# Two-layer compressed interaction network, summed over the embedding dimension

A Trainium2 kernel in raw Bass, and a series of changes to it. Each change is traced through the code, then its result is given.

The kernel first builds a coefficient table `c0`: the tensor engine multiplies `u_list` by `w1`, the scalar engine copies the results to `d0`, SP transfers rearrange them into `c0`, and the vector engine adds the mixed terms. It then walks 256 pairs of batch elements in 32 units of 8, with GpSimd copies and vector products filling a four-slot ring at `prod0`. For each group of four pairs, `sums` contracts products with fields over the 64 dimensions into two PSUM banks, and the scalar engine moves them to `s0[n % 2]`. Per batch of 32 pairs, `weigh` multiplies `s0` by the tables, `gather` supplies the transposed rows at `t2_0`, and `stage`, `take_out` and `store` write the output. Explicit semaphores order all of this, chiefly `filled`, `emptied`, `t2_moved`, `batch_done` and `out_ready`.

## The reference

~~~python
import numpy as np
import jax
import jax.numpy as jnp
def _softmax(x, axis=-1):
    return jax.nn.softmax(x, axis=axis)
def _gelu(x):
    return jax.nn.gelu(x, approximate=True)
def _silu(x):
    return jax.nn.silu(x)
def _sigmoid(x):
    return jax.nn.sigmoid(x)
def _layernorm(x, axis=-1, eps=1e-05):
    m = jnp.mean(x, axis=axis, keepdims=True)
    v = jnp.var(x, axis=axis, keepdims=True)
    return (x - m) / jnp.sqrt(v + eps)
def _scatter_add(tgt, idx, src, axis=0):
    return tgt.at[idx].add(src)
def _segment_sum(src, seg, n):
    return jax.ops.segment_sum(src, seg, n)
kernel_name = 'mk_rec_standalone_d1_rec_r8_6adf0b'
def setup_inputs(seed: int=0):
    np.random.seed(seed)
    _w = jnp.asarray
    def _rec_inputs():
        import jax
        import jax.numpy as jnp
        _rk = jax.random.key(seed)
        r_x = -0.000611745 + 1.00059 * jax.random.normal(jax.random.fold_in(_rk, 1), (512, 39, 64), jnp.float32)
        return r_x
    r_x = _rec_inputs()
    def _L0_rec_setup():
        import jax, jax.numpy as jnp
        import numpy as np
        B, M, D = (1024, 39, 64)
        H1, H2 = (128, 128)
        def _cin_forward(x, Ws):
            x0 = x
            h = x
            outs = []
            for W in Ws:
                h = jnp.einsum('bid,bjd,ijh->bhd', x0, h, W)
                outs.append(h)
            out = jnp.concatenate(outs, axis=1)
            return out.sum(axis=-1)
        key = jax.random.key(seed)
        kx, k0, k1 = jax.random.split(key, 3)
        x = jax.random.normal(kx, (B, M, D), dtype=jnp.float32)
        W0 = jax.random.uniform(k0, (M, M, H1), minval=-0.05, maxval=0.05, dtype=jnp.float32)
        W1 = jax.random.uniform(k1, (M, H1, H2), minval=-0.05, maxval=0.05, dtype=jnp.float32)
        return {'x': x, 'W0': W0, 'W1': W1}
    _L0_rec_all = _L0_rec_setup()
    _L0_rec_in = {k: v for k, v in _L0_rec_all.items() if k in ('W0', 'W1')}
    del _L0_rec_all
    return {'r_x': r_x, 'L0_rec_W0': _L0_rec_in['W0'], 'L0_rec_W1': _L0_rec_in['W1']}
def reference(r_x, L0_rec_W0, L0_rec_W1):
    import jax
    import jax.numpy as jnp
    def _L0_rec_ref(x, W0, W1):
        import jax, jax.numpy as jnp
        import numpy as np
        B, M, D = (1024, 39, 64)
        H1, H2 = (128, 128)
        def _cin_forward(x, Ws):
            x0 = x
            h = x
            outs = []
            for W in Ws:
                h = jnp.einsum('bid,bjd,ijh->bhd', x0, h, W)
                outs.append(h)
            out = jnp.concatenate(outs, axis=1)
            return out.sum(axis=-1)
        return _cin_forward(x, (W0, W1))
    y = _L0_rec_ref(r_x, L0_rec_W0, L0_rec_W1)
    return y
_drawn_inputs = setup_inputs
def setup_inputs(seed=0):
    import zlib
    import numpy as np
    out = dict(_drawn_inputs(seed))
    spreads = {}
    factors = {}
    for name, (base, spread) in spreads.items():
        noise = np.random.default_rng([zlib.crc32(name.encode()), seed]).standard_normal(out[name].shape)
        drawn = base * np.exp(spread * noise) if base else spread * noise
        out[name] = jnp.asarray(drawn.astype(out[name].dtype))
    for name, factor in factors.items():
        out[name] = (out[name] * factor).astype(out[name].dtype)
    return out
~~~

## The kernel

This version passes the check below.

~~~python
from contextlib import ExitStack
import concourse.bass as bass
from concourse import mybir
F32 = mybir.dt.float32
ALU = mybir.AluOpType
ONE = 20
PLACES = 40
H0 = list(range(20))
H1 = list(range(21, 40))
N0 = list(range(8))
P0 = list(range(8, 20))
P1 = list(range(21, 32))
N1 = list(range(32, 40))
ROWS = 32
ROW0 = (8, 0)
LIST = 230
SLOTS = 115
X_MAIN = 9
X_N1 = 58
X_N0 = 68
X_WORDS = 78
X_PLACES = list(range(11, 20)) + list(range(40)) + list(range(21, 30)) + N1 + [32, 33] + N0 + [0, 1]
COPY0, COPY1 = 9, 11
def lists():
    first = [(32 + i, 32 + (i + k) % 8) for k in (0, 2) for i in range(8)] + [(32 + i, 36 + i) for i in range(4)]
    first += [(i, (i - 9 + k) % 20) for i in range(20) for k in range(10)] + [(10 + i, i) for i in range(10)]
    main = [[(21 + i, 21 + (i + k) % 19) for k in range(10)] for i in range(19)]
    second = [(21 + i, ONE) for i in range(COPY0)] + [(i, (i + k) % 8) for k in (0, 2) for i in range(8)]
    second += sum(main[:9], [])
    second += [(29 + i, ONE) for i in range(COPY1)] + [(i, i + 4) for i in range(4)] + sum(main[9:], [])
    assert len(first) == len(second) == LIST
    return first, second
def is_extra(which, pair):
    return pair[0] in (N0 if which else N1)
def v_tables():
    names = [("A0", l) for l in H0] + [("AN", l) for l in H0] + [("AX", l) for l in N1]
    names += [("B0", l) for l in H1] + [("BN", l) for l in H1] + [("BX", l) for l in N0] + [("ZERO", 0)]
    return {name: i for i, name in enumerate(names)}
def terms(which, pair):
    table = v_tables()
    a, b = pair
    if b == ONE:
        return [(table["ZERO", 0], 0)]
    both = [(a, b)] if a == b else [(a, b), (b, a)]
    if is_extra(which, pair):
        return [(table["BX" if which else "AX", l], m) for l, m in both]
    kept = P1 if which else P0
    return [(table["AB"[which] + ("0" if m in kept else "N"), l], m) for l, m in both]
V_ROWS = len(v_tables())
def cin_kernel(nc: bass.Bass, x: bass.AP, u_list: bass.AP, w1: bass.AP, v_first: bass.AP, v_second: bass.AP,
               w0_t2: bass.AP, c1_x: bass.AP, out: bass.AP):
    P, ALL_PAIRS, _ = x.shape
    HID = w1.shape[2]
    HALF = P // 2
    PAIRS = 32
    UNIT = 8
    GROUP = 4
    B = 2 * PAIRS
    BATCHES = ALL_PAIRS // PAIRS
    BATCH_UNITS = PAIRS // UNIT
    UNITS = ALL_PAIRS // UNIT
    GROUPS = ALL_PAIRS // GROUP
    BATCH_GROUPS = PAIRS // GROUP
    BANK = 512
    PROD_RING = 4
    X_RING = 6
    PROD = UNIT * 2 * LIST
    XU = UNIT * X_WORDS
    WORDS = 53120
    DIRECT_BANKS = 8
    IN_BANK = BANK // HID
    MIXED = (SLOTS + IN_BANK - 1) // IN_BANK
    CROSS = COPY1
    ctx = ExitStack()
    with ctx:
        def sem(name):
            return ctx.enter_context(nc.semaphore(name))
        arena = ctx.enter_context(nc.sbuf_tensor("arena", [P, WORDS], F32))
        psum = ctx.enter_context(nc.psum_tensor("psum", [P, 8 * BANK], F32))
        used = [0]
        def take(words):
            at = used[0]
            used[0] += words
            assert used[0] <= WORDS
            return at
        def view(start, *dims, rows=(0, P)):
            return bass.AP(arena, rows[0] * WORDS + start, [[WORDS, rows[1] - rows[0]]] + [[s, n] for s, n in dims])
        def bank_view(start, *dims, rows=(0, P)):
            return bass.AP(psum, rows[0] * 8 * BANK + start,
                           [[8 * BANK, rows[1] - rows[0]]] + [[s, n] for s, n in dims])
        c0 = take(SLOTS * HID)
        s0 = [take(SLOTS * B) for _ in range(2)]
        prod0 = take(PROD_RING * PROD)
        x0 = take(X_RING * XU)
        w0_t2_0 = take(4 * HID)
        c1_x0 = take(CROSS * HID)
        t2_0 = take(2 * 4 * B)
        stage0 = take(2 * HID)
        out_sb0 = take(2 * HID)
        D_WORDS = ROWS * HID
        d0 = [prod0, prod0 + D_WORDS, prod0 + 2 * D_WORDS, s0[0]]
        w0_t2_second0 = prod0 + 3 * D_WORDS
        c1_x_second0 = w0_t2_second0 + 4 * HID
        assert c1_x_second0 + CROSS * HID <= x0
        v0 = t2_0
        assert v0 + V_ROWS * ROWS <= WORDS
        v_second0 = s0[0] + D_WORDS
        assert v_second0 + V_ROWS * ROWS <= s0[1]
        w1_0 = s0[1]
        u0 = w1_0 + PLACES * HID
        u_raw0 = u0 + 2 * LIST
        assert u_raw0 + 4 * LIST <= prod0
        c_zeroed = sem("c_zeroed")
        u_loaded = [sem(f"u_loaded{i}") for i in range(2)]
        u_ready = sem("u_ready")
        w1_loaded = [sem(f"w1_loaded{i}") for i in range(4)]
        v_loaded = sem("v_loaded")
        v_ready = sem("v_ready")
        out1_loaded = sem("out1_loaded")
        out1_ready = sem("out1_ready")
        direct_filled = sem("direct_filled")
        direct_copied = sem("direct_copied")
        c_landed = sem("c_landed")
        mixed_filled = sem("mixed_filled")
        c_added = sem("c_added")
        x_loaded = [sem(f"x_loaded{i}") for i in range(X_RING)]
        prod_ready = sem("prod_ready")
        copies_ready = sem("copies_ready")
        filled = sem("filled")
        emptied = sem("emptied")
        t2_moved = [sem(f"t2_moved{i}") for i in range(2)]
        batch_done = sem("batch_done")
        staged = sem("staged")
        out_ready = sem("out_ready")
        out_stored = sem("out_stored")
        W1_PIECES = [(0, 8), (8, 16), (16, 28), (28, 40)]
        DIRECT = [(g, which, q) for g in range(PLACES // 4) for which in range(2) for q in range(2)
                  if 4 * g >= ROW0[which] and 4 * g + 4 <= ROW0[which] + ROWS]
        def direct_slots(g, which, q):
            extra = g < 2 if which else g >= 8
            if which:
                return (COPY0 if extra else COPY0 + 16) if q == 0 else (COPY1 if extra else COPY1 + 4)
            return 20 if q == 0 and not extra else 0
        ZEROED = COPY0 + 16
        C_LANDED = 16 * 4 * len(DIRECT)
        FIRST_LIST, SECOND_LIST = lists()
        PAIR_OF = [FIRST_LIST[:SLOTS], SECOND_LIST[:SLOTS], FIRST_LIST[SLOTS:], SECOND_LIST[SLOTS:]]
        def mixed_bank(k):
            return k if k < 8 else k % 4
        COUPLES = [4, 6, 0]
        def couple(g):
            return g % 2 if g < BATCH_GROUPS else g % 3
        def last_user(g):
            earlier = [e for e in range(g) if couple(e) == couple(g)]
            return earlier[-1] if earlier else None
        SUMS_BEHIND = {16: 0, 20: 1, 24: 2, 28: 3}
        PRODUCTS_BEHIND = {7: 0, 10: 1, 13: 2, 16: 3}
        block = ctx.enter_context(nc.Block())
        @block.gpsimd
        def _(pool):
            nc.gpsimd.memset(view(c0, (1, ZEROED * HID)), 0.0).then_inc(c_zeroed, 1)
            for u in range(UNITS):
                x, to = x0 + u % X_RING * XU, prod0 + u % PROD_RING * PROD + LIST
                pool.wait_ge(x_loaded[u % X_RING], 16 * (u // X_RING + 1))
                if u < PROD_RING:
                    pool.wait_ge(c_landed, C_LANDED)
                    pool.wait_ge(out1_ready, 2)
                else:
                    pool.wait_ge(filled, 2 * (u - PROD_RING + 1))
                T, TO = (X_WORDS, UNIT), (2 * LIST, UNIT)
                nc.gpsimd.tensor_copy(view(to, TO, (1, COPY0)), view(x + X_MAIN + 21, T, (1, COPY0)))
                nc.gpsimd.tensor_copy(view(to + SLOTS, TO, (1, COPY1)), view(x + X_MAIN + 29, T, (1, COPY1)))\
                    .then_inc(copies_ready, 1)
        @block.sync
        def _(sp):
            def load_x(u):
                sp.dma_start(view(x0 + u % X_RING * XU, (X_WORDS, UNIT), (1, X_WORDS)),
                             x[:, u * UNIT:(u + 1) * UNIT, :]).then_inc(x_loaded[u % X_RING], 16)
            def load_u(which):
                sp.dma_start(view(u_raw0 + 2 * which * LIST, (1, 2 * LIST)), u_list[which]).then_inc(u_loaded[which], 16)
            def load_w1(i):
                f0, f1 = W1_PIECES[i]
                sp.dma_start(view(w1_0 + f0 * HID, (HID, f1 - f0), (1, HID)), w1[:, f0:f1, :])\
                    .then_inc(w1_loaded[i], 16)
            load_u(1)
            load_w1(0)
            load_u(0)
            for i in range(1, len(W1_PIECES)):
                load_w1(i)
            sp.dma_start(view(v0, (1, V_ROWS * ROWS)), v_first).then_inc(v_loaded, 16)
            sp.dma_start(view(v_second0, (1, V_ROWS * ROWS)), v_second).then_inc(v_loaded, 16)
            sp.wait_ge(c_zeroed, 1)
            for i, (g, which, q) in enumerate(DIRECT):
                sp.wait_ge(direct_copied, i + 1)
                j = direct_slots(g, which, q)
                c = 2 * q + which
                row = ROWS * c + 4 * g - ROW0[which]
                for f in range(4):
                    sp.dma_start(view(c0 + j * HID, (HID, SLOTS - j), (1, HID), rows=(row + f, row + f + 1)),
                                 view(d0[c] + (4 * g - ROW0[which] + f) * HID, (1, HID), rows=(j, SLOTS)))\
                        .then_inc(c_landed, 16)
                if i == 8:
                    sp.dma_start(view(w0_t2_0, (1, 4 * HID)), w0_t2[0]).then_inc(out1_loaded, 16)
                    sp.dma_start(view(w0_t2_second0, (1, 4 * HID)), w0_t2[1]).then_inc(out1_loaded, 16)
                    sp.dma_start(view(c1_x0, (1, CROSS * HID)), c1_x[0]).then_inc(out1_loaded, 16)
                    sp.dma_start(view(c1_x_second0, (1, CROSS * HID)), c1_x[1]).then_inc(out1_loaded, 16)
            for u in range(X_RING):
                load_x(u)
            def gather(n):
                sp.wait_ge(emptied, BATCH_GROUPS * (n + 1))
                if n == 0:
                    sp.wait_ge(c_added, MIXED)
                if n >= 2:
                    sp.wait_ge(batch_done, n - 1)
                for c in range(4):
                    row = ROWS * c + ONE - ROW0[c % 2]
                    sp.dma_start(view(t2_0 + (4 * (n % 2) + c) * B, (1, B), rows=(0, SLOTS)),
                                 view(s0[n % 2], (B, SLOTS), (1, B), rows=(row, row + 1))).then_inc(t2_moved[n % 2], 16)
            def store(n):
                sp.wait_ge(out_ready, n + 1)
                sp.dma_start(out[n * B:(n + 1) * B, :], view(out_sb0, (1, 2 * HID), rows=(0, HALF)))\
                    .then_inc(out_stored, 16)
            for u in range(UNITS):
                if u + X_RING < UNITS:
                    sp.wait_ge(filled, 2 * (u + 1))
                    load_x(u + X_RING)
                n, turn = divmod(u, BATCH_UNITS)
                if turn == BATCH_UNITS - 1:
                    gather(n)
                if turn == 1 and n >= 2:
                    store(n - 2)
            for n in range(BATCHES - 2, BATCHES):
                store(n)
            sp.wait_ge(out_stored, 16 * BATCHES)
        @block.vector
        def _(dve):
            add = nc.vector.tensor_tensor
            mult = nc.vector.tensor_tensor
            for which in (1, 0):
                raw = u_raw0 + 2 * which * LIST
                dve.wait_ge(u_loaded[which], 16)
                add(view(u0 + which * LIST, (1, LIST)), view(raw, (1, LIST)), view(raw + LIST, (1, LIST)), ALU.add)\
                    .then_inc(u_ready, 1)
            dve.wait_ge(v_loaded, 32)
            v = view(v0, (1, V_ROWS * ROWS))
            add(v, v, view(v_second0, (1, V_ROWS * ROWS)), ALU.add).then_inc(v_ready, 1)
            dve.wait_ge(out1_loaded, 64)
            for at, second, words in ((w0_t2_0, w0_t2_second0, 4 * HID), (c1_x0, c1_x_second0, CROSS * HID)):
                w = view(at, (1, words))
                add(w, w, view(second, (1, words)), ALU.add).then_inc(out1_ready, 1)
            def products(u):
                x, to = x0 + u % X_RING * XU, prod0 + u % PROD_RING * PROD
                dve.wait_ge(x_loaded[u % X_RING], 16 * (u // X_RING + 1))
                if u >= PROD_RING:
                    dve.wait_ge(filled, 2 * (u - PROD_RING + 1))
                T, TO = (X_WORDS, UNIT), (2 * LIST, UNIT)
                second = to + LIST
                main, half = x + X_MAIN, x + X_MAIN + 21
                mult(view(to + 20, TO, (10, 20), (1, 10)), view(main, T, (1, 20), (0, 10)),
                     view(x, T, (1, 20), (1, 10)), ALU.mult)
                mult(view(to + 220, TO, (1, 10)), view(main + 10, T, (1, 10)), view(main, T, (1, 10)), ALU.mult)
                mult(view(to, TO, (8, 2), (1, 8)), view(x + X_N1, T, (0, 2), (1, 8)), view(x + X_N1, T, (2, 2), (1, 8)),
                     ALU.mult)
                mult(view(second + 9, TO, (8, 2), (1, 8)), view(x + X_N0, T, (0, 2), (1, 8)),
                     view(x + X_N0, T, (2, 2), (1, 8)), ALU.mult)
                mult(view(to + 16, TO, (LIST + 110, 2), (1, 4)), view(x + X_N1, T, (X_N0 - X_N1, 2), (1, 4)),
                     view(x + X_N1 + 4, T, (X_N0 - X_N1, 2), (1, 4)), ALU.mult)
                mult(view(second + 25, TO, (10, 9), (1, 10)), view(half, T, (1, 9), (0, 10)),
                     view(half, T, (1, 9), (1, 10)), ALU.mult)
                mult(view(second + 130, TO, (10, 10), (1, 10)), view(half + 9, T, (1, 10), (0, 10)),
                     view(half + 9, T, (1, 10), (1, 10)), ALU.mult).then_inc(prod_ready, 1)
            def take_out(n):
                dve.wait_ge(staged, n + 1)
                if n >= 1:
                    dve.wait_ge(out_stored, 16 * n)
                add(view(out_sb0, (1, 2 * HID), rows=(0, HALF)),
                    bank_view((2 + n % 2) * BANK, (1, 2 * HID), rows=(0, HALF)),
                    view(stage0, (1, 2 * HID), rows=(0, HALF)), ALU.add).then_inc(out_ready, 1)
            dve.wait_ge(c_landed, C_LANDED)
            for k in range(MIXED):
                words = min(IN_BANK, SLOTS - IN_BANK * k) * HID
                c = view(c0 + k * BANK, (1, words))
                dve.wait_ge(mixed_filled, k + 1)
                add(c, c, bank_view(mixed_bank(k) * BANK, (1, words)), ALU.add).then_inc(c_added, 1)
                if k in PRODUCTS_BEHIND:
                    products(PRODUCTS_BEHIND[k])
            for u in range(BATCH_UNITS, UNITS):
                n, turn = divmod(u, BATCH_UNITS)
                if turn == 2 and n >= 2:
                    take_out(n - 2)
                products(u)
            for n in range(BATCHES - 2, BATCHES):
                take_out(n)
        @block.scalar
        def _(act):
            for i, (g, which, q) in enumerate(DIRECT):
                act.wait_ge(direct_filled, i + 1)
                nc.scalar.copy(view(d0[2 * q + which] + (4 * g - ROW0[which]) * HID, (1, 4 * HID), rows=(0, SLOTS)),
                               bank_view(i % DIRECT_BANKS * BANK, (1, 4 * HID), rows=(0, SLOTS)))\
                    .then_inc(direct_copied, 1)
            def stage(n):
                act.wait_ge(batch_done, n + 1)
                if n >= 1:
                    act.wait_ge(out_ready, n)
                nc.scalar.copy(view(stage0, (1, 2 * HID), rows=(0, HALF)),
                               bank_view((2 + n % 2) * BANK, (1, 2 * HID), rows=(HALF, P))).then_inc(staged, 1)
            act.wait_ge(c_landed, C_LANDED)
            act.wait_ge(v_ready, 1)
            for g in range(GROUPS):
                n, in_batch = divmod(g, BATCH_GROUPS)
                at = COUPLES[couple(g)] * BANK
                act.wait_ge(filled, g + 1)
                nc.scalar.copy(view(s0[n % 2] + 8 * in_batch, (1, 2), (B, SLOTS), (2, GROUP)),
                               bank_view(at, (BANK, 2), (GROUP, SLOTS), (1, GROUP))).then_inc(emptied, 1)
                if in_batch == 2 and n >= 2:
                    stage(n - 2)
            for n in range(BATCHES - 2, BATCHES):
                stage(n)
        @block.tensor
        def _(pe):
            for i, (g, which, q) in enumerate(DIRECT):
                for piece, (f0, _) in enumerate(W1_PIECES):
                    if 4 * g == f0 and (i == 0 or DIRECT[i - 1][0] != g):
                        pe.wait_ge(w1_loaded[piece], 16)
                if i == 0:
                    pe.wait_ge(u_ready, 1)
                if which == 0:
                    pe.wait_ge(u_ready, 2)
                if i >= DIRECT_BANKS:
                    pe.wait_ge(direct_copied, i - DIRECT_BANKS + 1)
                nc.tensor.matmul(bank_view(i % DIRECT_BANKS * BANK, (1, 4 * HID), rows=(0, SLOTS)),
                                 view(u0 + which * LIST + q * SLOTS, (1, SLOTS)),
                                 view(w1_0 + 4 * g * HID, (1, 4 * HID)), start=True, stop=True).then_inc(direct_filled, 1)
            def mixed(k):
                bank = mixed_bank(k)
                if k < 8:
                    pe.wait_ge(direct_copied, len(DIRECT) - DIRECT_BANKS + k + 1)
                else:
                    pe.wait_ge(c_added, k - 8 + 1 if k < 12 else k - 4 + 1)
                first = [True] * 4
                for j in range(IN_BANK * k, min(IN_BANK * k + IN_BANK, SLOTS)):
                    of = [terms(c % 2, PAIR_OF[c][j]) for c in range(4)]
                    for t in range(2):
                        for c in range(4):
                            if t >= len(of[c]):
                                continue
                            row, m = of[c][t]
                            done = nc.tensor.matmul(
                                bank_view(bank * BANK + j % IN_BANK * HID, (1, HID), rows=(ROWS * c, ROWS * c + ROWS)),
                                view(v0 + row * ROWS, (1, ROWS)), view(w1_0 + m * HID, (1, HID)),
                                start=first[c], stop=True, skip_group_check=True)
                            first[c] = False
                done.then_inc(mixed_filled, 1)
            def sums(g):
                u, turn = divmod(g, 2)
                before = last_user(g)
                if before is not None:
                    pe.wait_ge(emptied, before + 1)
                else:
                    pe.wait_ge(c_added, COUPLES[couple(g)] + 2 if g < BATCH_GROUPS else MIXED)
                if turn == 0:
                    pe.wait_ge(prod_ready, u + 1)
                    pe.wait_ge(copies_ready, u + 1)
                for m in range(GROUP):
                    pair = GROUP * turn + m
                    for r in range(2):
                        rows = (HALF * r, HALF * r + HALF)
                        for c in range(4):
                            which, q = c % 2, c // 2
                            done = nc.tensor.matmul(
                                bank_view((COUPLES[couple(g)] + r) * BANK + m, (GROUP, SLOTS),
                                          rows=(ROWS * c, ROWS * c + ROWS)),
                                view(x0 + u % X_RING * XU + pair * X_WORDS + X_MAIN + ROW0[which], (1, ROWS), rows=rows),
                                view(prod0 + u % PROD_RING * PROD + pair * 2 * LIST + which * LIST + q * SLOTS, (1, SLOTS),
                                     rows=rows), start=True, stop=True)
                done.then_inc(filled, 1)
            def weigh(n, turn):
                at = (2 + n % 2) * BANK
                if turn == 0:
                    pe.wait_ge(emptied, BATCH_GROUPS * (n + 1))
                    if n == 0:
                        pe.wait_ge(c_added, MIXED)
                    if n >= 2:
                        pe.wait_ge(out_ready, n - 1)
                each = -(-SLOTS // BATCH_UNITS)
                for j in range(each * turn, min(each * turn + each, SLOTS)):
                    side = j % 2
                    rows = (HALF * side, HALF * side + HALF)
                    sums_of = view(s0[n % 2] + j * B, (1, B))
                    nc.tensor.matmul(bank_view(at + HID, (1, HID), rows=rows), sums_of, view(c0 + j * HID, (1, HID)),
                                     start=j < 2, stop=True, skip_group_check=True)
                if turn < BATCH_UNITS - 1:
                    return
                if n == 0:
                    pe.wait_ge(out1_ready, 2)
                for j in range(CROSS):
                    side = j % 2
                    nc.tensor.matmul(bank_view(at, (1, HID), rows=(HALF * side, HALF * side + HALF)),
                                     view(s0[n % 2] + j * B, (1, B)), view(c1_x0 + j * HID, (1, HID)),
                                     start=False, stop=True, skip_group_check=True)
                pe.wait_ge(t2_moved[n % 2], 64 * (n // 2 + 1))
                for c in range(4):
                    side = 1 - c % 2
                    done = nc.tensor.matmul(bank_view(at, (1, HID), rows=(HALF * side, HALF * side + HALF)),
                                            view(t2_0 + (4 * (n % 2) + c) * B, (1, B), rows=(0, SLOTS)),
                                            view(w0_t2_0 + c * HID, (1, HID), rows=(0, SLOTS)),
                                            start=False, stop=True, skip_group_check=True)
                done.then_inc(batch_done, 1)
            pe.wait_ge(v_ready, 1)
            for k in range(MIXED):
                mixed(k)
                if k in SUMS_BEHIND:
                    sums(2 * SUMS_BEHIND[k])
                    sums(2 * SUMS_BEHIND[k] + 1)
            for u in range(BATCH_UNITS, UNITS):
                n, turn = divmod(u, BATCH_UNITS)
                sums(2 * u)
                sums(2 * u + 1)
                weigh(n - 1, turn)
            for turn in range(BATCH_UNITS):
                weigh(BATCHES - 1, turn)
def kernel(r_x, L0_rec_W0, L0_rec_W1):
    import numpy as _np
    import concourse.bacc as _bacc
    from concourse import mybir as _mybir
    from concourse.bass_utils import run_bass_kernel_spmd as _run
    x, w0, w1 = (_np.asarray(a) for a in (r_x, L0_rec_W0, L0_rec_W1))
    batch, fields, dim = x.shape
    hid = w0.shape[2]
    f32 = _np.float32
    def field(place):
        return place if place < ONE else place - 1
    by_row = x.reshape(batch // 2, 2, fields, dim).transpose(1, 3, 0, 2).reshape(2 * dim, batch // 2, fields)
    places = _np.ones((2 * dim, batch // 2, PLACES), f32)
    for p in H0 + H1:
        places[:, :, p] = by_row[:, :, field(p)]
    w1_places = _np.zeros((hid, PLACES, w1.shape[2]), f32)
    for p in H0 + H1:
        w1_places[:, p] = w1[field(p)]
    both = lists()
    u_list = _np.zeros((2, hid, 2, LIST), f32)
    w0_t2 = _np.zeros((2, 2 * dim, 4, hid), f32)
    for which in range(2):
        for i, (a, b) in enumerate(both[which]):
            if b == ONE:
                continue
            q, j = divmod(i, SLOTS)
            u_list[which, :, 0, i] = w0[field(a), field(b)]
            if a != b:
                u_list[which, :, 1, i] = w0[field(b), field(a)]
            if not is_extra(which, (a, b)):
                w0_t2[0, j, 2 * q + which] = w0[field(a), field(b)]
                if a != b:
                    w0_t2[1, j, 2 * q + which] = w0[field(b), field(a)]
    c1_x = _np.zeros((2, 128, COPY1, hid), f32)
    for q, first, slots in ((0, 21, range(COPY0)), (1, 29, range(1, COPY1))):
        for j in slots:
            for c in H0:
                c1_x[0, ROWS * (2 * q + 1) + c, j] = w0[field(first + j), field(c)]
                c1_x[1, ROWS * (2 * q + 1) + c, j] = w0[field(c), field(first + j)]
    v = _np.zeros((2, hid, V_ROWS, ROWS), f32)
    for (name, l), row in v_tables().items():
        if name == "ZERO":
            continue
        which = "AB".index(name[0])
        own, far, near, kept = (H1, H0, N0, P1) if which else (H0, H1, N1, P0)
        for r in range(ROWS):
            c = r + ROW0[which]
            if c == ONE:
                continue
            if name[1] == "X":
                full, single = c in near and (c - l) % 2 == 1, False
            elif c in far:
                full, single = True, False
            else:
                full = name[1] == "N" and c in kept and (l not in kept or c > l)
                single = name[1] == "N" and c == l
            if full or single:
                v[0, :, row, r] = w0[field(l), field(c)]
            if full:
                v[1, :, row, r] = w0[field(c), field(l)]
    laid_out = (("x", places[:, :, X_PLACES]), ("u_list", u_list.reshape(2, hid, -1)), ("w1", w1_places),
                ("v_first", v[0].reshape(hid, -1)), ("v_second", v[1].reshape(hid, -1)),
                ("w0_t2", w0_t2.reshape(2, 128, -1)), ("c1_x", c1_x.reshape(2, 128, -1)))
    nc = _bacc.Bacc("TRN2", target_bir_lowering=False, num_devices=1)
    arrays, args = {}, []
    for name, a in laid_out:
        a = _np.ascontiguousarray(a)
        arrays[f"in_{name}"] = a
        args.append(nc.dram_tensor(f"in_{name}", a.shape, _mybir.dt.from_np(a.dtype), kind="ExternalInput").ap())
    out_shape = (batch, w0.shape[2] + w1.shape[2])
    args.append(nc.dram_tensor("out", out_shape, _mybir.dt.float32, kind="ExternalOutput").ap())
    cin_kernel(nc, *args)
    r = _run(nc, [arrays], core_ids=[0])
    return r.results[0]["out"]
~~~

## The check

Each version is built for the chip and then run in the instruction-level simulator with its race detector on. The run must end, and the outputs must be finite and agree with the reference within bounds. A version can fail by a data race (a PSUM bank conflict among them), a semaphore race, a deadlock, NaN or inf, wrong values, a read of memory that it has not written, or a refusal by the build. The simulator fills memory that was never written with NaN and refuses most reads of bytes that still belong to an earlier tile.

## Change 1, to the kernel above

~~~diff
--- before.py
+++ after.py
@@ -304,16 +304,16 @@
                     act.wait_ge(out_ready, n)
                 nc.scalar.copy(view(stage0, (1, 2 * HID), rows=(0, HALF)),
                                bank_view((2 + n % 2) * BANK, (1, 2 * HID), rows=(HALF, P))).then_inc(staged, 1)
-            act.wait_ge(c_landed, C_LANDED)
             act.wait_ge(v_ready, 1)
+            act.wait_ge(out1_ready, 2)
             for g in range(GROUPS):
                 n, in_batch = divmod(g, BATCH_GROUPS)
                 at = COUPLES[couple(g)] * BANK
+                if in_batch == 0 and n >= 2:
+                    stage(n - 2)
                 act.wait_ge(filled, g + 1)
                 nc.scalar.copy(view(s0[n % 2] + 8 * in_batch, (1, 2), (B, SLOTS), (2, GROUP)),
                                bank_view(at, (BANK, 2), (GROUP, SLOTS), (1, GROUP))).then_inc(emptied, 1)
-                if in_batch == 2 and n >= 2:
-                    stage(n - 2)
             for n in range(BATCHES - 2, BATCHES):
                 stage(n)
         @block.tensor
~~~

In the scalar block, the change replaces the wait on `c_landed` with one on `out1_ready` and runs `stage(n - 2)` before a batch's first copy instead of after its third. Two things are to be checked: whether the DMA reads of `d0[3]` are ordered before the first copy writes `s0[0]`, and whether the `batch_done` and `out_ready` counts `stage(n - 2)` awaits can arrive without that batch's copies.

The last entry of `d0` is `s0[0]`, so the transfers with `q` and `which` both 1 read words that the first scalar copy overwrites. `DIRECT` has 32 entries of four transfers, so `C_LANDED` is 16 * 4 * 32 = 2048. The vector engine keeps `dve.wait_ge(c_landed, C_LANDED)` ahead of its first `c_added`. `sums(0)` waits for `c_added` at `COUPLES[0] + 2`, which is 6, and the first copy waits for `filled` at 1, which `sums(0)` supplies. All 128 transfers have therefore landed before `s0[0]` is rewritten.

Before copy 8n, `stage(n - 2)` needs `batch_done` at n-1, given by `weigh(n - 2, 3)`. The tensor engine issues that after `sums(8n - 1)` and before `sums(8n)`. `sums(8n - 1)` asks for `emptied` at 8n-3, and `gather(n - 2)` asks for 8n-8; 8n copies already stand ahead.

From n = 3, `out_ready` at n-2 comes from `take_out(n - 3)`. That needs `stage(n - 3)`, run before copy 8n-8, and, from n = 4, `store(n - 4)`. No copy of batch n is needed, so no wait closes a circle.

Verdict: it passes the check.

Result: the version passed the check.

## Change 2, to the kernel above

~~~diff
--- before.py
+++ after.py
@@ -310,14 +310,22 @@
                 n, in_batch = divmod(g, BATCH_GROUPS)
                 at = COUPLES[couple(g)] * BANK
                 act.wait_ge(filled, g + 1)
-                nc.scalar.copy(view(s0[n % 2] + 8 * in_batch, (1, 2), (B, SLOTS), (2, GROUP)),
-                               bank_view(at, (BANK, 2), (GROUP, SLOTS), (1, GROUP))).then_inc(emptied, 1)
+                for odd in range(2):
+                    for q in range(2):
+                        done = nc.scalar.copy(
+                            view(s0[n % 2] + 8 * in_batch + 2 * odd, (1, 2), (B, SLOTS), (4, 2),
+                                 rows=(HALF * q, HALF * q + HALF)),
+                            bank_view(at + 2 * SLOTS * q, (BANK, 2), (2, SLOTS), (1, 2),
+                                      rows=(HALF * odd, HALF * odd + HALF)))
+                done.then_inc(emptied, 1)
                 if in_batch == 2 and n >= 2:
                     stage(n - 2)
             for n in range(BATCHES - 2, BATCHES):
                 stage(n)
         @block.tensor
         def _(pe):
+            for which in (1, 0):
+                pass
             for i, (g, which, q) in enumerate(DIRECT):
                 for piece, (f0, _) in enumerate(W1_PIECES):
                     if 4 * g == f0 and (i == 0 or DIRECT[i - 1][0] != g):
~~~

The change splits the scalar engine's copy of each group into four half-partition copies and adds an empty loop to the tensor block, leaving `sums` as printed. Two things are to be checked: whether the `psum` partitions and columns each copy reads hold the sums its `s0` destination is meant to receive, and whether the single `emptied` increment on the last copy covers all four.

`sums` writes item 115 * q + j of list `which` for pair m at partitions 32 * (2 * q + which) onward, column 4 * j + m. The upper 64 partitions thus hold the second half of each list, and four adjacent columns hold the four pairs of one slot.

The copy for (`odd`, `q`) reads partitions from 64 * odd at column 230 * q + 2 * j + m with m below 2, and writes partitions from 64 * q at slot j, pair 2 * m + odd. With `odd` and `q` both 0, j = 1 and m = 0, it reads column 2, the sum of slot 0 for pair 2, and stores it as slot 1 for pair 0. With `odd` 1 and `q` 0, items 115 onward go to the rows of items 0 to 114. A column fits its destination only at slot 0, pair 0 of the lower half and slot 114, pair 3 of the upper half.

`emptied` does hold: it sits on the last copy of an in-order queue, once per group. Columns 0 to 459 were all written, so the values are finite. `gather` then moves misplaced sums, `weigh` applies the slots' coefficients to sums of other slots and pairs, and the output is wrong.

Verdict: it gives wrong values.

Result: the version gave wrong values.

~~~text
output 0 (512, 256): relative error 1.428e+00 (under 2e-2 is asked for); farthest at (257, 228): -62.12462615966797 for 56.125343322753906
~~~

## Change 3, to the kernel above

~~~diff
--- before.py
+++ after.py
@@ -128,7 +128,7 @@
         copies_ready = sem("copies_ready")
         filled = sem("filled")
         emptied = sem("emptied")
-        t2_moved = [sem(f"t2_moved{i}") for i in range(2)]
+        t2_moved = sem("t2_moved")
         batch_done = sem("batch_done")
         staged = sem("staged")
         out_ready = sem("out_ready")
@@ -215,7 +215,7 @@
                 for c in range(4):
                     row = ROWS * c + ONE - ROW0[c % 2]
                     sp.dma_start(view(t2_0 + (4 * (n % 2) + c) * B, (1, B), rows=(0, SLOTS)),
-                                 view(s0[n % 2], (B, SLOTS), (1, B), rows=(row, row + 1))).then_inc(t2_moved[n % 2], 16)
+                                 view(s0[n % 2], (B, SLOTS), (1, B), rows=(row, row + 1))).then_inc(t2_moved, 16)
             def store(n):
                 sp.wait_ge(out_ready, n + 1)
                 sp.dma_start(out[n * B:(n + 1) * B, :], view(out_sb0, (1, 2 * HID), rows=(0, HALF)))\
@@ -310,14 +310,22 @@
                 n, in_batch = divmod(g, BATCH_GROUPS)
                 at = COUPLES[couple(g)] * BANK
                 act.wait_ge(filled, g + 1)
-                nc.scalar.copy(view(s0[n % 2] + 8 * in_batch, (1, 2), (B, SLOTS), (2, GROUP)),
-                               bank_view(at, (BANK, 2), (GROUP, SLOTS), (1, GROUP))).then_inc(emptied, 1)
+                for odd in range(2):
+                    for q in range(2):
+                        done = nc.scalar.copy(
+                            view(s0[n % 2] + 8 * in_batch + 2 * odd, (1, 2), (B, SLOTS), (4, 2),
+                                 rows=(HALF * q, HALF * q + HALF)),
+                            bank_view(at + 2 * SLOTS * q, (BANK, 2), (2, SLOTS), (1, 2),
+                                      rows=(HALF * odd, HALF * odd + HALF)))
+                done.then_inc(emptied, 1)
                 if in_batch == 2 and n >= 2:
                     stage(n - 2)
             for n in range(BATCHES - 2, BATCHES):
                 stage(n)
         @block.tensor
         def _(pe):
+            for which in (1, 0):
+                pass
             for i, (g, which, q) in enumerate(DIRECT):
                 for piece, (f0, _) in enumerate(W1_PIECES):
                     if 4 * g == f0 and (i == 0 or DIRECT[i - 1][0] != g):
@@ -398,7 +406,7 @@
                     nc.tensor.matmul(bank_view(at, (1, HID), rows=(HALF * side, HALF * side + HALF)),
                                      view(s0[n % 2] + j * B, (1, B)), view(c1_x0 + j * HID, (1, HID)),
                                      start=False, stop=True, skip_group_check=True)
-                pe.wait_ge(t2_moved[n % 2], 64 * (n // 2 + 1))
+                pe.wait_ge(t2_moved, 64 * (n + 1))
                 for c in range(4):
                     side = 1 - c % 2
                     done = nc.tensor.matmul(bank_view(at, (1, HID), rows=(HALF * side, HALF * side + HALF)),
~~~

The change replaces the two `t2_moved` semaphores with one, splits each scalar group copy into four, and adds an empty loop to the tensor block. Two things are to be checked: whether `t2_moved` reaching `64 * (n + 1)` implies that all four transfers of `gather(n)` have landed, and whether the four copies read `psum` in the layout that `sums` writes.

`gather(0)` adds 4 * 16 = 64 to `t2_moved`, and `gather(1)` adds another 64 to the same semaphore. `gather(1)` waits for `emptied` at 16; its `batch_done` wait applies only `if n >= 2`. The copies of sixteen groups need `filled` at 16, which `sums(15)` gives before the tensor engine reaches `pe.wait_ge(t2_moved, 64 * (n + 1))` in `weigh(0, 3)`. Between the two gathers SP waits on `filled` alone while loading x, so all eight transfers can be in flight while that wait stands at 64.

The Trainium skill's DMA page says that when two DMAs in flight share a semaphore, the later one's increments can fill the earlier one's count. Three transfers of `gather(0)` give 48 and increments of `gather(1)` can make up the rest, which passes the wait with a fourth row at `t2_0` still missing. The wait is a semaphore race, on a chip as well.

The copies are a second fault: they read columns two to a slot, while `sums` writes four to a slot. That spoils values, which are compared only after the run ends, so the race is met first.

Verdict: it fails with a semaphore race.

Result: the version failed with a semaphore race.

~~~text
SemaphoreRace: PE (I-2898) waits for semaphore $127 t2_moved >= 64, which can be met by SP (I-376) (incremented it to 16), SP (I-377) (incremented it to 32), SP (I-378) (incremented it to 48), SP (I-379) (incremented it to 64) and also by SP (I-377) (incremented it to 32), SP (I-378) (incremented it to 48), SP (I-379) (incremented it to 64), SP (I-389) (incremented it to 80): on hardware the wait may pass after either.
~~~
